# A change to a kernel

A Trainium2 kernel in raw Bass for eight cores. Each change is traced through the code before it is run; then its result is given, and at the end why.

## The inputs

From the reference program:

~~~python
kernel_name = 'mk_sandwich_d1_jaxref_1024_6cc695'
def setup_inputs(seed: int = 0):
    np.random.seed(seed)
    _w = jnp.asarray
    def _L0_attn_setup():
        import jax, jax.numpy as jnp
        import numpy as np
        D_MODEL = 1024
        N_HEADS = 16
        D_HEAD = D_MODEL // N_HEADS
        EPS = 1e-06
        def _phi(x):
            return jax.nn.elu(x) + 1.0
        key = jax.random.key(seed)
        k1, k2, k3 = jax.random.split(key, 3)
        x = jax.random.normal(k1, (4, 4096, D_MODEL), dtype=jnp.float32)
        s = 1.0 / np.sqrt(D_MODEL)
        w_qkv = jax.random.uniform(k2, (3 * D_MODEL, D_MODEL), minval=-s, maxval=s, dtype=jnp.float32)
        w_out = jax.random.uniform(k3, (D_MODEL, D_MODEL), minval=-s, maxval=s, dtype=jnp.float32)
        return {'x': x, 'w_qkv': w_qkv, 'w_out': w_out}
    _L0_attn_in = _L0_attn_setup()
    def _L0_ffn_setup():
        import math
        import jax, jax.numpy as jnp
        import numpy as np
        B, T, D = (4, 4096, 1024)
        H = 16
        HD = D // H
        CAP = int(4096 * 0.125)
        DFF = int(D * 4 * 2 / 3)
        EPS = 1e-06
        def rmsnorm(x, g):
            return x * jax.lax.rsqrt(jnp.mean(x * x, axis=-1, keepdims=True) + EPS) * g
        key = jax.random.key(seed)
        ks = jax.random.split(key, 9)
        s = lambda k, shape: jax.random.normal(k, shape, jnp.float32) * 0.02
        return {'x': jax.random.normal(ks[0], (B, T, D), jnp.float32), 'w_router': s(ks[1], (D,)), 'W_qkv': s(ks[2], (3 * D, D)), 'W_out': s(ks[3], (D, D)), 'g1': jnp.ones((D,), jnp.float32), 'g2': jnp.ones((D,), jnp.float32), 'W1': s(ks[4], (DFF, D)), 'W2': s(ks[5], (DFF, D)), 'W3': s(ks[6], (D, DFF))}
    _L0_ffn_in = _L0_ffn_setup()
    _d = {
        "L0_attn_x": _L0_attn_in["x"],
        "L0_attn_w_qkv": _L0_attn_in["w_qkv"],
        "L0_attn_w_out": _L0_attn_in["w_out"],
        "L0_ffn_w_router": _L0_ffn_in["w_router"],
        "L0_ffn_W_qkv": _L0_ffn_in["W_qkv"],
        "L0_ffn_W_out": _L0_ffn_in["W_out"],
        "L0_ffn_g1": _L0_ffn_in["g1"],
        "L0_ffn_g2": _L0_ffn_in["g2"],
        "L0_ffn_W1": _L0_ffn_in["W1"],
        "L0_ffn_W2": _L0_ffn_in["W2"],
        "L0_ffn_W3": _L0_ffn_in["W3"],
    }
    _x0 = _d["L0_attn_x"]
    _d["L0_attn_x"] = jax.random.normal(jax.random.fold_in(jax.random.key(seed), 1), (16, 2048, 1024), dtype=_x0.dtype)
    del _x0
    return _d
~~~

## The kernel

This version passes the check below. Parts that the changes do not touch are left out, as marked.

~~~python
import contextlib
import numpy as np
import ml_dtypes
import concourse.bass as bass
import concourse.mybir as mybir
from concourse.bass_utils import run_bass_kernel_spmd
from concourse.bass_core_rust import IndirectOffsetOnAxis
# ... lines 8 to 13 stand in the diff
D = 1024
L = 2048
T = 16
DFF = 2730
NFFC = 22
NB = 2
NTI = NB * T
EPS_LN = 1e-5
EPS_RMS = 1e-6
# ... lines 23 to 36 stand in the diff
        return []
# ... lines 38 to 65 left out
    kind, blk, p = key
# ... lines 67 to 106 left out
def build_program():
    nc = bass.Bass("TRN2", target_bir_lowering=False)
    x_in = nc.dram_tensor("x_in", [NB, L, D], F32, kind="ExternalInput")
# ... lines 110 to 119 left out
    wr_in = nc.dram_tensor("wr_in", [128, D], F32, kind="ExternalInput")
    g12_in = nc.dram_tensor("g12_in", [128, 16], F32, kind="ExternalInput")
    c_identb = nc.dram_tensor("c_identb", [128, 128], BF16, kind="ExternalInput")
    c_triu = nc.dram_tensor("c_triu", [128, 128], BF16, kind="ExternalInput")
    c_low = nc.dram_tensor("c_low", [128, 128], BF16, kind="ExternalInput")
# ... lines 125 to 143 stand in the diff
        wq = tkt("wq", [128, 8, 8, 128], BF16)
        wk = tkt("wk", [128, 8, 8, 128], BF16)
        wv = tkt("wv", [128, 8, 1024], BF16)
        wo = tkt("wo", [128, 8, 1024], BF16)
        x_sb = tkt("x_sb", [128, 3, 1024], F32)
        xln = tkt("xln", [128, 2, 1024], BF16)
        xT = tkt("xT", [128, 2, 8, 512], BF16)
        qT = tkt("qT", [128, 2, 8, 512], BF16)
        kT = tkt("kT", [128, 2, 8, 512], BF16)
        vv = tkt("vv", [128, 8, 16, 65], BF16)
        kk = tkt("kk", [128, 2, 1024], BF16)
# ... lines 155 to 163 stand in the diff
        S_sb = tkt("S_sb", [128, 8, 130], BF16)
# ... lines 165 to 171 stand in the diff
        rs2 = tkt("rs2", [128, NTI], F32)
        rs4 = tkt("rs4", [128, NTI], F32)
# ... lines 174 to 193 stand in the diff
        rl2 = sbt("rl2", [128, 8], F32)
        rr2 = sbt("rr2", [128, 8], F32)
        nmx = sbt("nmx", [128, 2, 4, 2, 8], F32)
# ... lines 197 to 200 left out
        mvp = sbt("mvp", [128, 8, 2], F32)
        rlp = sbt("rlp", [128, 8], F32)
        rrp = sbt("rrp", [128, 8], F32)
        offp = sbt("offp", [128, 8], F32)
        xs = sbt("xs", [128, 2, 4, 1024], BF16)
# ... lines 206 to 210 left out
        def slt(name, shape, dt):
            return sel.enter_context(nc.sbuf_tensor(name, shape, dt))
        fwq = slt("fwq_sb", [128, 8, 8, 128], BF16)
# ... lines 214 to 227 stand in the diff
            return ffn.enter_context(nc.sbuf_tensor(name, shape, dt))
        w12 = fft("w12_sb", [128, W12_SLOTS, 8, 128], BF16)
        w3 = fft("w3_sb", [128, NFFC, 1024], BF16)
# ... lines 231 to 249 stand in the diff
        ld_w12 = [sem(f"ld_w12{i}") for i in range(W12_SLOTS)]
        st_sel = [sem(f"st_sel{i}") for i in range(2)]
        v_init = sem("v_init")
        v_mv1, a_rs1, v_xln, p_xt, a_xt = sem("v_mv1"), sem("a_rs1"), sem("v_xln"), sem("p_xt"), sem("a_xt")
        p_qk, a_exp, g_min, v_phi = sem("p_qk"), sem("a_exp"), sem("g_min"), sem("v_phi")
        p_v, a_v, p_kt, a_kk = sem("p_v"), sem("a_v"), sem("p_kt"), sem("a_kk")
        p_at, v_mask, p_o, v_norm = sem("p_at"), sem("v_mask"), sem("p_o"), sem("v_norm")
        p_kv, a_S, p_ot, a_ot = sem("p_kv"), sem("a_S"), sem("p_ot"), sem("a_ot")
        p_wo, a_ao, v_mv2, a_rs2 = sem("p_wo"), sem("a_ao"), sem("v_mv2"), sem("a_rs2")
# ... lines 259 to 265 stand in the diff
        p_sc, a_pt, p_pv, v_fnorm = sem("p_sc"), sem("a_pt"), sem("p_pv"), sem("v_fnorm")
        p_fo, a_fo, p_op, v_op = sem("p_fo"), sem("a_fo"), sem("p_op"), sem("v_op")
        a_rr2, v_hn2, p_h2, v_h2 = sem("a_rr2"), sem("v_hn2"), sem("p_h2"), sem("v_h2")
        p_ffa, a_sil, p_ffg, v_act = sem("p_ffa"), sem("a_sil"), sem("p_ffg"), sem("v_act")
        p_w3, v_xp, v_mvp, a_rrp, v_fin = sem("p_w3"), sem("v_xp"), sem("v_mvp"), sem("a_rrp"), sem("v_fin")
        pa_ctx = contextlib.ExitStack()
        pd = [pa_ctx.enter_context(nc.psum_tensor(f"pd{i}", [128, 512], F32)) for i in range(3)]
        pat = pa_ctx.enter_context(nc.psum_tensor("pat", [128, 2, 512], F32))
        po = pa_ctx.enter_context(nc.psum_tensor("po", [128, 512], F32))
# ... lines 275 to 278 left out
        sc = [ps_ctx.enter_context(nc.psum_tensor(f"sc{i}", [128, 2, 512], F32)) for i in range(2)]
# ... lines 280 to 286 stand in the diff
        def ring_bank(key):
            return pd[RING_NO[key] % 3]
# ... lines 289 to 303 left out
        def done(e, s):
            e.drain().then_inc(s, 1)
        def slot_uses(i, n):
# ... lines 307 to 318 stand in the diff
            return fd[FRING_NO[key] % 2]
# ... lines 320 to 336 left out
        SLOTS = score_order()
# ... lines 338 to 345 left out
        FFN = ffn_order()
        FFN_NO = {key: n for n, key in enumerate(FFN)}
        h1f = h1T[:].bitcast(F32)
        def xp_rows(m):
            return h1f[:, 0, 4 * (m % 2):4 * (m % 2) + 4, :].rearrange("a k e -> a (k e)")
        def fin_rows(m):
            return h1f[:, 1, 4 * (m % 2):4 * (m % 2) + 4, :].rearrange("a k e -> a (k e)")
        def ff_slot(n):
            return ff[(n + 1) % 4]
        def sync_program(e):
            def load_x(n):
                if n >= 3:
                    e.wait_ge(v_xln, n - 2)
# ... lines 359 to 412 stand in the diff
            for p in range(8):
# ... lines 414 to 419 left out
            for k in range(8):
                e.dma_start(out=wo[:, k, :], in_=awo[k]).then_inc(ld_wo, 16)
            def clamp(key):
                m = phi_no(key)
# ... lines 424 to 440 stand in the diff
            for p in range(8):
# ... lines 442 to 447 left out
            def gather(b):
                e.wait_ge(v_selid, b + 1)
                if b:
# ... lines 451 to 459 stand in the diff
                e.dma_start(out=w12[:, i % W12_SLOTS, :, :], in_=w12_in[i].rearrange("a (k e) -> a k e", k=8)
# ... lines 461 to 478 left out
                load_w12(i)
# ... lines 480 to 488 stand in the diff
                    out=out_rows, out_offset=IndirectOffsetOnAxis(selid[:, n:n + 1], 0),
                    in_=fin_rows(n), in_offset=None,
                    element_offset=(n // 4) * L * D).then_inc(st_sel[n % 2], 16)
        def tensor_program(e):
            def claim(key):
                g = RING_NO[key]
                if g >= 3:
                    s, count = ring_read(RING[g - 3])
                    e.wait_ge(s, count)
# ... lines 498 to 504 stand in the diff
                    r = e.matmul(dst[:, k * 128:(k + 1) * 128], xln[:, n % 2, k * 128:(k + 1) * 128], identb[:],
                                 start=True, stop=True, is_transpose=True)
# ... lines 507 to 555 left out
            def scores(j, rnd):
                blk, t = divmod(j, 4)
# ... lines 558 to 563 stand in the diff
                                     kT[64 * s:64 * s + 64, blk % 2, p, t * 128:(t + 1) * 128],
# ... lines 565 to 567 left out
            def attend(j, rnd):
# ... lines 569 to 571 left out
                e.wait_ge(v_mask, 3 * j + rnd + 1)
# ... lines 573 to 591 left out
                for p in pairs:
                    c0 = 65 * (p % 4)
                    for s in range(2):
                        r = e.matmul(pS[p // 4][64 * s:64 * s + 64, c0:c0 + 65],
                                     kk[:, j % 2, p * 128 + 64 * s:p * 128 + 64 * s + 64],
                                     vv[:, slot, 2 * p + s, :], start=(first and p % 4 == 0),
# ... lines 598 to 607 stand in the diff
# ... lines 608 to 619 left out
                for key in g[2:3]:
# ... lines 621 to 626 stand in the diff
                if 0 <= w < NTI:
# ... lines 628 to 636 left out
# ... lines 637 to 643 stand in the diff
                    s, count = f_read(FRING[g - 2])
                    e.wait_ge(s, count)
            def slot_claim(key):
                n = SLOT_NO[key]
                if n >= 2:
                    s, count = slot_read(SLOTS[n - 2])
                    e.wait_ge(s, count)
# ... lines 651 to 866 left out
        def vector_program(e):
            def x_stats(n):
                e.wait_ge(ld_x[n % 3], 16 * slot_uses(n, 3))
                if n:
                    e.wait_ge(v_mv1, n)
# ... lines 872 to 883 stand in the diff
# ... lines 884 to 890 left out
                e.scalar_tensor_tensor(dst[:, blk % 2, p, :], ring_bank(key)[:], 0.0, ee[:, m % 3, :],
                                       ALU.max, ALU.add).then_inc(v_phi, 1)
# ... lines 893 to 900 left out
            def normal(j, rnd):
# ... lines 902 to 911 left out
                e.tensor_tensor(oo[:, j % 2, 128 * pairs[0]:128 * pairs[0] + 64 * nh].rearrange(
                                    "a (h e) -> a h e", e=64),
                                src[:, :, 0:64], bass.AP(den, 0, [[6, 128], [1, nh], [0, 64]]),
                                ALU.mult).then_inc(v_norm, 1)
            def ao_stats(w):
                e.wait_ge(a_ao, 2 * w + 2)
# ... lines 918 to 979 stand in the diff
                if now:
# ... lines 981 to 988 left out
# ... lines 989 to 995 stand in the diff
                if now:
# ... lines 997 to 1049 stand in the diff
                e.tensor_scalar(hn[:, t % 2, :], xs[:, b, t, :], rr1[:, n:n + 1], None, ALU.mult).then_inc(v_hn1, 1)
            def gain(kind, b, t, made, s):
# ... lines 1052 to 1054 left out
                e.tensor_tensor(dst[:, b, :, t * 128:(t + 1) * 128],
                                f_bank16((kind, b, t))[:].rearrange("a (k e) -> a k e", k=8),
                                bass.AP(g12, g0, [[16, 128], [1, 8], [0, 128]]), ALU.mult).then_inc(s, 1)
# ... lines 1058 to 1100 left out
            def last_rows(m):
# ... lines 1102 to 1110 left out
                e.drain()
                for half in range(2):
                    e.bn_stats(bnp[:, 6 * half:6 * half + 6], xp_rows(m)[:, half * 512:half * 512 + 512])
# ... lines 1114 to 1136 stand in the diff
                        gain("h1", b, t - 1, p_h1, v_h1)
                gain("h1", b, 3, p_h1, v_h1)
            for b in range(NB):
# ... lines 1140 to 1165 left out
            second_norm(1, 3)
# ... lines 1167 to 1174 stand in the diff
                e.drain()
# ... lines 1176 to 1182 stand in the diff
# ... lines 1183 to 1201 left out
            def k_copy(j):
# ... lines 1203 to 1205 left out
                e.copy(kk[:, j % 2, :], ring_bank16(("kt", j))[:]).then_inc(a_kk, 1)
            def o_copy(w):
# ... lines 1208 to 1210 left out
# ... lines 1211 to 1219 stand in the diff
                    for s in range(2):
                        e.copy(S_sb[64 * s:64 * s + 64, 4 * m:4 * m + 4, 65 * s:65 * s + 65],
                               pS[m][64 * s:64 * s + 64, 0:260].rearrange("a (p e) -> a p e", e=65)).then_inc(a_S, 1)
            def ao_rstd(z):
                e.wait_ge(v_mv2, z + 1)
# ... lines 1225 to 1237 stand in the diff
                x_spread(n)
            for u in range(NPER):
# ... lines 1240 to 1246 stand in the diff
                for key in g[0:1]:
                    evacuate(key)
                if 0 <= w < NTI:
# ... lines 1250 to 1256 stand in the diff
                for key in g[2:3]:
# ... lines 1258 to 1264 stand in the diff
                if n < NTI:
                    x_spread(n)
                if now:
# ... lines 1268 to 1274 left out
            done(e, token_end)
# ... lines 1276 to 1283 stand in the diff
                e.copy((qfT if kind == "fq" else kfT)[:, b, p, :], f_bank((kind, b, p))[:]).then_inc(a_fqk, 1)
            def fv_copy(b, g):
                t, half = divmod(g, 2)
# ... lines 1287 to 1387 left out
def kernel(L0_attn_x, L0_attn_w_qkv, L0_attn_w_out, L0_ffn_w_router,
# ... lines 1389 to 1401 left out
    consts = dict(
        c_identb=np.eye(128, dtype=np.float32).astype(ml_dtypes.bfloat16),
        c_triu=(rows[:, None] <= rows[None, :]).astype(ml_dtypes.bfloat16),
        c_low=later.T.astype(ml_dtypes.bfloat16),
# ... lines 1406 to 1412 stand in the diff
    def pair_chunks(w):
        n = w.shape[0] // 128
        return np.ascontiguousarray(w.reshape(n, 128, 8, 128).transpose(0, 3, 2, 1)).reshape(n, 128, 1024)
# ... lines 1416 to 1435 left out
        wr_in=np.ascontiguousarray(np.tile(wr[None, :], (128, 1))),
        g12_in=np.ascontiguousarray(np.concatenate(
            [np.asarray(L0_ffn_g1, np.float32).reshape(8, 128).T,
             np.asarray(L0_ffn_g2, np.float32).reshape(8, 128).T], axis=1)),
# ... lines 1440 to 1442 left out
    for core in range(8):
# ... lines 1444 to 1449 left out
~~~

## The check

Each version is built for the chip and then run in the instruction-level simulator with its race detector on. The run must end, and the outputs must be finite and agree with the reference within bounds. A version can fail by a data race, a semaphore race, a deadlock, NaN or inf, wrong values, a read of memory that it has not written, or a refusal by the build. The simulator fills memory that was never written with NaN and refuses most reads of bytes that still belong to an earlier tile. The race detector takes semaphore waits and drains, with what follows from them, as order. Queue order serves between TensorE's matmuls and transposes, except in the row-tile case below; on another engine it does not order a compute instruction's write after an earlier compute instruction's read, whatever the distance. It also counts as data races, when nothing orders them, two engines on one PSUM bank and 32-partition quadrant, reads included; two matmuls from different row tiles of one tiling mode into one bank and quadrant; and two Pool instructions in which different Q7 cores both read or both write the same 16 partitions, the cores being counted from each operand's start partition. A wait on an engine's compute instruction covers its earlier compute instructions. Most reads of SBUF or PSUM bytes last written under another tensor's name are refused, padding included.

## Change 1, to the kernel above

~~~diff
--- before.py
+++ after.py
@@ -8,6 +8,7 @@
 F32 = mybir.dt.float32
 BF16 = mybir.dt.bfloat16
 U32 = mybir.dt.uint32
+F16 = mybir.dt.float16
 ALU = mybir.AluOpType
 ACT = mybir.ActivationFunctionType
 AX = mybir.AxisListType
@@ -23,14 +24,16 @@
 EPS_DEN = 1e-6
 NBLK = NTI // 4
 ROUNDS = ((0, 1, 2), (3, 4, 5), (6, 7))
-LAG_J, LAG_W, LAG_Z = 4, 5, 6
-NPER = NTI + LAG_Z
-XW = 1028
+LAG_J, LAG_W, LAG_Z, LAG_Y = 4, 5, 6, 7
+NPER = NTI + LAG_Y
+SW = 5
+M_X, R_3, G_A, S_W = 0, 2, 3, 4
 KOFF = (0, 512, 896, 1152)
 MAXROUNDS = ((0, 1), (2,), (3,))
 EXPROUNDS = ((0,), (1,), (2, 3))
 N_W12 = 2 * NFFC
 W12_SLOTS = 18
+XR = 4
 def dense_of(u):
     blk, t = divmod(u, 4)
     if blk >= NBLK:
@@ -125,19 +128,24 @@
     c_negq = nc.dram_tensor("c_negq", [128, 128], BF16, kind="ExternalInput")
     c_negk = nc.dram_tensor("c_negk", [128, 128], BF16, kind="ExternalInput")
     c_pick = nc.dram_tensor("c_pick", [128, 1024], BF16, kind="ExternalInput")
-    c_iota512 = nc.dram_tensor("c_iota512", [128, 512], F32, kind="ExternalInput")
+    c_identf = nc.dram_tensor("c_identf", [128, 128], F32, kind="ExternalInput")
+    c_iota512 = nc.dram_tensor("c_iota512", [128, 512], F16, kind="ExternalInput")
     c_idpc = nc.dram_tensor("c_idpc", [128, 32], BF16, kind="ExternalInput")
     out = nc.dram_tensor("out", [NB, L, D], F32, kind="ExternalOutput")
-    x1scr = nc.dram_tensor("x1scr", [NB, L, XW], F32)
-    srow_scr = nc.dram_tensor("srow_scr", [NB, 2048], F32)
+    kept_scr = nc.dram_tensor("kept_scr", [NB, 128, T * SW], F32)
     with contextlib.ExitStack() as ctx:
         def sbt(name, shape, dt):
             return ctx.enter_context(nc.sbuf_tensor(name, shape, dt))
         identb = sbt("identb", [128, 128], BF16)
         triu = sbt("triu", [128, 128], BF16)
+        identf = sbt("identf", [128, 128], F32)
+        low = sbt("low", [128, 128], BF16)
         s_pm = sbt("s_pm", [128, 32], F32)
         selid = sbt("selid", [128, 8], U32)
+        keptid = sbt("keptid", [128, 8], U32)
         sumw = sbt("sumw", [128, 1], F32)
+        cnt = sbt("cnt", [128, T, T + 3], F32)
+        rank = sbt("rank", [128, NB, T], F32)
         tok = contextlib.ExitStack()
         def tkt(name, shape, dt):
             return tok.enter_context(nc.sbuf_tensor(name, shape, dt))
@@ -155,9 +163,9 @@
         at_sb = tkt("at_sb", [128, 2, 8, 128], BF16)
         oo = tkt("oo", [128, 2, 1024], BF16)
         oT = tkt("oT", [128, 2, 1024], BF16)
-        ao = tkt("ao", [128, 2, 1024], F32)
-        xr = tkt("xr", [128, 3, XW], F32)
-        yy = tkt("yy", [128, 2, 1024], F32)
+        ao = tkt("ao", [128, 1024], F32)
+        xr = tkt("xr", [128, XR, 1024], F32)
+        sbc = tkt("sbc", [128, 2048], F32)
         ee = tkt("ee", [128, 3, 512], BF16)
         junk_a = tkt("junk_a", [128, 1024], BF16)
         junk_v = tkt("junk_v", [128, 1024], BF16)
@@ -165,7 +173,7 @@
         wrbc = tkt("wrbc", [128, 1024], F32)
         bn6 = tkt("bn6", [128, 2, 12], F32)
         den = tkt("den", [128, 6], F32)
-        mv1 = tkt("mv1", [128, NTI, 2], F32)
+        kept = tkt("kept", [128, NTI, SW], F32)
         mv2 = tkt("mv2", [128, NTI, 2], F32)
         lnv = tkt("lnv", [128, 4, NTI], F32)
         rs1 = tkt("rs1", [128, NTI], F32)
@@ -174,20 +182,22 @@
         ssq = tkt("ssq", [128, NTI], F32)
         dot = tkt("dot", [128, NTI], F32)
         ga = tkt("ga", [128, NTI], F32)
-        ga1 = tkt("ga1", [128, NTI], F32)
+        neg = tkt("neg", [128, NTI], F32)
+        off = tkt("off", [128, NTI], F32)
         gb = tkt("gb", [128, NTI], F32)
         tok.close()
-        low = sbt("low", [128, 128], BF16)
         negq = sbt("negq", [128, 128], BF16)
         negk = sbt("negk", [128, 128], BF16)
         pick = sbt("pick", [128, 8, 128], BF16)
-        iota512 = sbt("iota512", [128, 512], F32)
+        iota512 = sbt("iota512", [128, 512], F16)
         idpc = sbt("idpc", [128, 16, 2], BF16)
         g12 = sbt("g12", [128, 16], F32)
-        cnt = sbt("cnt", [128, 3, 16], F32)
-        rank = sbt("rank", [128, 16], F32)
         selc = sbt("selc", [128, 8], F32)
-        selv = sbt("selv", [128, 4], F32)
+        selv = sbt("selv", [128, 2, 4], F32)
+        back = sbt("back", [128, 8, SW], F32)
+        k1 = sbt("k1", [128, 8], F32)
+        k2 = sbt("k2", [128, 8], F32)
+        k3 = sbt("k3", [128, 8], F32)
         rl = sbt("rl", [128, 8], F32)
         rr1 = sbt("rr1", [128, 8], F32)
         sq2 = sbt("sq2", [128, 8], F32)
@@ -214,14 +224,12 @@
         fwk = slt("fwk_sb", [128, 8, 8, 128], BF16)
         fwv = slt("fwv_sb", [128, 8, 1024], BF16)
         fwo = slt("fwo_sb", [128, 8, 1024], BF16)
-        xg = slt("xg", [128, 4, XW], F32)
+        xg = slt("xg", [128, 4, 1024], F32)
         kfT = slt("kfT", [128, 2, 8, 512], BF16)
         fv = slt("fv", [128, 2, 4, 16, 65], BF16)
         PT = slt("PT", [128, 2, 2, 1280], BF16)
         of = slt("of", [128, 2, 4, 128], BF16)
-        sbc = slt("sbc", [128, 2048], F32)
         oh = slt("oh", [128, 2, 512], BF16)
-        junk_f = slt("junk_f", [128, 2048], BF16)
         sel.close()
         ffn = contextlib.ExitStack()
         def fft(name, shape, dt):
@@ -231,19 +239,18 @@
         act = fft("act", [128, 2, NFFC, 512], BF16)
         sil = fft("sil", [128, 4, 512], BF16)
         ffn.close()
-        xg2 = sbt("xg2", [128, 8, XW], F32)
+        xg2 = sbt("xg2", [128, 8, 1024], F32)
         def sem(name):
             return ctx.enter_context(nc.semaphore(name))
-        ld_const, ld_late = sem("ld_const"), sem("ld_late")
+        ld_ident, ld_const, ld_late = sem("ld_ident"), sem("ld_const"), sem("ld_late")
         ld_wq = [sem(f"ld_wq{p}") for p in range(8)]
         ld_wk = [sem(f"ld_wk{p}") for p in range(8)]
         ld_wv, ld_wo = sem("ld_wv"), sem("ld_wo")
         ld_x = [sem(f"ld_x{i}") for i in range(3)]
-        ld_xr = [sem(f"ld_xr{i}") for i in range(3)]
-        st_out = [sem(f"st_out{i}") for i in range(2)]
-        st_x1 = [sem(f"st_x1{i}") for i in range(3)]
-        st_srow = [sem(f"st_srow{i}") for i in range(2)]
-        ld_srow = sem("ld_srow")
+        ld_xr = [sem(f"ld_xr{i}") for i in range(XR)]
+        st_out = [sem(f"st_out{i}") for i in range(XR)]
+        st_kept = [sem(f"st_kept{i}") for i in range(NB)]
+        ld_back = [sem(f"ld_back{i}") for i in range(4)]
         ld_xg = [sem(f"ld_xg{i}") for i in range(4)]
         ld_xg2 = [sem(f"ld_xg2{i}") for i in range(8)]
         ld_fv, ld_fo, ld_w3 = sem("ld_fv"), sem("ld_fo"), sem("ld_w3")
@@ -259,7 +266,9 @@
         v_x1, a_rs3, v_ssw, a_rs4 = sem("v_x1"), sem("a_rs3"), sem("v_ssw"), sem("a_rs4")
         v_gab, g_y, v_dot, v_score = sem("v_gab"), sem("g_y"), sem("v_dot"), sem("v_score")
         token_end = sem("token_end")
-        v_count, v_hot, p_sel, v_selid = sem("v_count"), sem("v_hot"), sem("p_sel"), sem("v_selid")
+        p_row, v_row = sem("p_row"), sem("v_row")
+        v_hot, p_sel, v_selid = sem("v_hot"), sem("p_sel"), sem("v_selid")
+        v_k2, v_x1g = sem("v_k2"), sem("v_x1g")
         v_finit, a_rr1, v_hn1, p_h1, v_h1 = sem("v_finit"), sem("a_rr1"), sem("v_hn1"), sem("p_h1"), sem("v_h1")
         p_fqk, a_fqk, p_fv, a_fv = sem("p_fqk"), sem("a_fqk"), sem("p_fv"), sem("a_fv")
         p_max, v_max, v_hl, p_nt, a_nt = sem("p_max"), sem("v_max"), sem("v_hl"), sem("p_nt"), sem("a_nt")
@@ -280,7 +289,7 @@
         pv = ps_ctx.enter_context(nc.psum_tensor("pv", [128, 2, 512], F32))
         ps_ctx.close()
         ff = [ctx.enter_context(nc.psum_tensor(f"ff{i}", [128, 2, 512], F32)) for i in range(4)]
-        x1_rows = x1scr.rearrange("b l d -> (b l) d")
+        kept_rows = kept_scr.rearrange("b p (c i) -> (b p c) i", i=SW)
         out_rows = out.rearrange("b l d -> (b l) d")
         RING = ring_order()
         RING_NO = {key: g for g, key in enumerate(RING)}
@@ -307,12 +316,10 @@
             return i // n + 1
         def token_phase_over(e):
             e.wait_ge(token_end, 3)
-            for s in range(2):
-                e.wait_ge(st_out[s], 16 * (NTI // 2))
-            for s in range(3):
-                e.wait_ge(st_x1[s], 16 * slot_uses(NTI - 3 + (s - NTI) % 3, 3))
+            for s in range(XR):
+                e.wait_ge(st_out[s], 16 * (NTI // XR))
             for b in range(NB):
-                e.wait_ge(st_srow[b], 16 * T)
+                e.wait_ge(st_kept[b], 16)
         FRING = select_ring()
         FRING_NO = {key: g for g, key in enumerate(FRING)}
         def f_bank(key):
@@ -359,54 +366,41 @@
                 e.dma_start(out=x_sb[:, n % 3, :],
                             in_=x_in[n // T, (n % T) * 128:(n % T + 1) * 128, :]).then_inc(ld_x[n % 3], 16)
             def load_residual(z):
-                if z >= 3:
-                    e.wait_ge(st_x1[z % 3], 16 * slot_uses(z - 3, 3))
-                    e.wait_ge(g_y, z - 2)
-                e.dma_start(out=xr[:, z % 3, 0:D],
-                            in_=x_in[z // T, (z % T) * 128:(z % T + 1) * 128, :]).then_inc(ld_xr[z % 3], 16)
+                if z >= XR:
+                    e.wait_ge(st_out[z % XR], 16 * slot_uses(z - XR, XR))
+                e.dma_start(out=xr[:, z % XR, :],
+                            in_=x_in[z // T, (z % T) * 128:(z % T + 1) * 128, :]).then_inc(ld_xr[z % XR], 16)
             def store_default(z):
                 e.wait_ge(g_y, z + 1)
                 e.dma_start(out=out[z // T, (z % T) * 128:(z % T + 1) * 128, :],
-                            in_=yy[:, z % 2, :]).then_inc(st_out[z % 2], 16)
-            def store_x1(z):
-                e.wait_ge(v_gab, z + 1)
-                e.wait_ge(a_rs3, z + 1)
-                e.dma_start(out=x1scr[z // T, (z % T) * 128:(z % T + 1) * 128, :],
-                            in_=xr[:, z % 3, :]).then_inc(st_x1[z % 3], 16)
-            def store_score(z):
-                e.wait_ge(v_score, z + 1)
-                e.dma_start(out=bass.AP(srow_scr, z * 128, [[1, 128], [1, 1]]),
-                            in_=s_pm[:, z:z + 1]).then_inc(st_srow[z // T], 16)
+                            in_=xr[:, z % XR, :]).then_inc(st_out[z % XR], 16)
+            def store_kept(b):
+                e.wait_ge(v_score, 16 * b + 16)
+                e.dma_start(out=kept_scr[b], in_=kept[:, 16 * b:16 * b + 16, :].rearrange("a c i -> a (c i)")
+                            ).then_inc(st_kept[b], 16)
             load_x(0)
-            e.dma_start(out=identb[:], in_=c_identb[:, :]).then_inc(ld_const, 16)
+            e.dma_start(out=identb[:], in_=c_identb[:, :]).then_inc(ld_ident, 16)
             load_x(1)
             load_x(2)
-            for dst, src in ((wrbc, wr_in), (triu, c_triu)):
+            for dst, src in ((wrbc, wr_in), (triu, c_triu), (identf, c_identf), (low, c_low)):
                 e.dma_start(out=dst[:], in_=src[:, :]).then_inc(ld_const, 16)
             for n in range(3, 6):
                 load_x(n)
             for u in range(NPER):
-                n, z = u + 4, u - LAG_Z
+                n, z, y = u + 4, u - LAG_Z, u - LAG_Y
                 if n + 2 < NTI:
                     load_x(n + 2)
+                if 0 <= y < NTI:
+                    store_default(y)
                 if 0 <= z + 1 < NTI:
                     load_residual(z + 1)
-                if z >= 1:
-                    store_score(z - 1)
-                    store_default(z - 1)
-                if z >= 0:
-                    store_x1(z)
-            store_score(NTI - 1)
-            store_default(NTI - 1)
+                if y in (T - 1, NTI - 1):
+                    store_kept(y // T)
             token_phase_over(e)
-            for dst, src in ((low, c_low), (negq, c_negq), (negk, c_negk), (iota512, c_iota512), (g12, g12_in)):
+            for dst, src in ((negq, c_negq), (negk, c_negk), (iota512, c_iota512), (g12, g12_in)):
                 e.dma_start(out=dst[:], in_=src[:, :]).then_inc(ld_late, 16)
             e.dma_start(out=idpc[:], in_=c_idpc.rearrange("a (c i) -> a c i", i=2)).then_inc(ld_late, 16)
             e.dma_start(out=pick[:], in_=c_pick.rearrange("a (p k) -> a p k", p=8)).then_inc(ld_late, 16)
-            for b in range(NB):
-                if b:
-                    e.wait_ge(v_count, b)
-                e.dma_start(out=sbc[:], in_=bass.AP(srow_scr, b * 2048, [[0, 128], [1, 2048]])).then_inc(ld_srow, 16)
             for s in range(2):
                 e.wait_ge(st_sel[s], 16 * 4)
         def gpsimd_program(e):
@@ -424,17 +418,15 @@
                 e.wait_ge(a_exp, m + 1)
                 e.tensor_scalar(ee[:, m % 3, :], ee[:, m % 3, :], 1.0, 0.0, ALU.min, ALU.max).then_inc(g_min, 1)
             def default_rows(z):
-                e.wait_ge(v_gab, z + 1)
-                if z >= 2:
-                    e.wait_ge(st_out[z % 2], 16 * slot_uses(z - 2, 2))
-                e.tensor_scalar(yy[:, z % 2, :], xr[:, z % 3, 0:D], ga1[:, z:z + 1], gb[:, z:z + 1],
+                e.wait_ge(v_dot, z + 1)
+                e.tensor_scalar(xr[:, z % XR, :], xr[:, z % XR, :], kept[:, z, G_A:G_A + 1], gb[:, z:z + 1],
                                 ALU.mult, ALU.add).then_inc(g_y, 1)
             for u in range(NPER):
                 z = u - LAG_Z
                 for key in dense_of(u):
                     if key[0] != "v":
                         clamp(key)
-                if z >= 0:
+                if 0 <= z < NTI:
                     default_rows(z)
             done(e, token_end)
             token_phase_over(e)
@@ -451,9 +443,13 @@
                     e.wait_ge(v_hn1, 4 * b)
                 for t in range(4):
                     e.indirect_dma_start(
-                        out=xg[:, t, :], out_offset=None, in_=x1_rows,
+                        out=back[:, 4 * b + t, :], out_offset=None, in_=kept_rows,
+                        in_offset=IndirectOffsetOnAxis(keptid[:, b * 4 + t:b * 4 + t + 1], 0),
+                        element_offset=b * L * SW).then_inc(ld_back[t], 16)
+                    e.indirect_dma_start(
+                        out=xg[:, t, :], out_offset=None, in_=out_rows,
                         in_offset=IndirectOffsetOnAxis(selid[:, b * 4 + t:b * 4 + t + 1], 0),
-                        element_offset=b * L * XW).then_inc(ld_xg[t], 16)
+                        element_offset=b * L * D).then_inc(ld_xg[t], 16)
             def load_w12(i):
                 if i >= W12_SLOTS:
                     e.wait_ge(p_ffg, FFN_NO[((i - W12_SLOTS) // 2, 1)] + 1)
@@ -480,9 +476,11 @@
             e.wait_ge(p_ffg, len(FFN))
             for n in range(8):
                 e.indirect_dma_start(
-                    out=xg2[:, n, :], out_offset=None, in_=x1_rows,
+                    out=xg2[:, n, :], out_offset=None, in_=out_rows,
                     in_offset=IndirectOffsetOnAxis(selid[:, n:n + 1], 0),
-                    element_offset=(n // 4) * L * XW).then_inc(ld_xg2[n], 16)
+                    element_offset=(n // 4) * L * D).then_inc(ld_xg2[n], 16)
+            for n in range(8):
+                e.wait_ge(ld_xg2[n], 16)
             for n in range(8):
                 e.wait_ge(v_fin, n + 1)
                 e.indirect_dma_start(
@@ -498,7 +496,7 @@
             def x_transpose(n):
                 e.wait_ge(v_xln, n + 1)
                 if n == 0:
-                    e.wait_ge(ld_const, 16 * 3)
+                    e.wait_ge(ld_ident, 16)
                 claim(("xt", n))
                 dst = ring_bank16(("xt", n))
                 for k in range(8):
@@ -558,6 +556,8 @@
                 e.wait_ge(v_phi, 16 * (blk + 1))
                 if 3 * j + rnd:
                     e.wait_ge(v_mask, 3 * j + rnd)
+                if rnd == 0 and j > LAG_Y - LAG_J:
+                    e.wait_ge(v_row, j - (LAG_Y - LAG_J))
                 for i, p in enumerate(ROUNDS[rnd]):
                     for s in range(2):
                         r = e.matmul(pat[:, s, i * 128:(i + 1) * 128],
@@ -598,10 +598,20 @@
                                      stop=(p % 4 == 3), skip_group_check=True)
                 if rnd == 2:
                     r.then_inc(p_kv, 1)
+            def score_row(y):
+                j = y + LAG_Y - LAG_J
+                e.wait_ge(v_score, y + 1)
+                e.wait_ge(v_mask, min(3 * j + 2, 3 * NTI))
+                if y == 0:
+                    e.wait_ge(ld_const, 16 * 4)
+                else:
+                    e.wait_ge(v_row, y)
+                e.matmul(pat[:, 1, 384:512], bass.AP(s_pm, y, [[NTI, 128], [0, 128]]), identf[:],
+                         start=True, stop=True, is_transpose=True).then_inc(p_row, 1)
             for n in range(4):
                 x_transpose(n)
             for u in range(NPER):
-                n, j, w = u + 4, u - LAG_J, u - LAG_W
+                n, j, w, y = u + 4, u - LAG_J, u - LAG_W, u - LAG_Y
                 g = dense_of(u)
                 now = 0 <= j < NTI
                 if now:
@@ -621,6 +631,9 @@
                     dense(key)
                 if now:
                     attend(j, 1)
+                if 0 <= y < NTI:
+                    score_row(y)
+                if now:
                     scores(j, 2)
                 for key in g[3:4]:
                     dense(key)
@@ -637,7 +650,7 @@
                 for key in g[5:6]:
                     dense(key)
             token_phase_over(e)
-            e.wait_ge(ld_late, 16 * 7)
+            e.wait_ge(ld_late, 16 * 6)
             def f_claim(key):
                 g = FRING_NO[key]
                 if g >= 2:
@@ -872,12 +885,12 @@
                 for c in range(2):
                     e.bn_stats(bn6[:, 0, 6 * c:6 * c + 6], x_sb[:, n % 3, 512 * c:512 * c + 512])
                 e.drain()
-                e.bn_aggr(mv1[:, n, :], bn6[:, 0, :]).then_inc(v_mv1, 1)
+                e.bn_aggr(kept[:, n, M_X:M_X + 2], bn6[:, 0, :]).then_inc(v_mv1, 1)
             def x_normal(n):
                 e.wait_ge(a_rs1, n + 1)
                 if n >= 2:
                     e.wait_ge(p_xt, n - 1)
-                e.tensor_scalar(xln[:, n % 2, :], x_sb[:, n % 3, :], mv1[:, n, 0:1], rs1[:, n:n + 1],
+                e.tensor_scalar(xln[:, n % 2, :], x_sb[:, n % 3, :], kept[:, n, M_X:M_X + 1], rs1[:, n:n + 1],
                                 ALU.subtract, ALU.mult).then_inc(v_xln, 1)
             def phi(key):
                 if key[0] == "v":
@@ -918,62 +931,85 @@
                 if w:
                     e.wait_ge(v_mv2, w)
                 for c in range(2):
-                    e.bn_stats(bn6[:, 1, 6 * c:6 * c + 6], ao[:, w % 2, 512 * c:512 * c + 512])
+                    e.bn_stats(bn6[:, 1, 6 * c:6 * c + 6], ao[:, 512 * c:512 * c + 512])
                 e.drain()
                 e.bn_aggr(mv2[:, w, :], bn6[:, 1, :]).then_inc(v_mv2, 1)
             def residual(z):
-                row = xr[:, z % 3, :]
+                row = xr[:, z % XR, :]
                 e.wait_ge(a_rs2, z + 1)
-                if z >= 3:
-                    e.wait_ge(st_x1[z % 3], 16 * slot_uses(z - 3, 3))
-                e.tensor_tensor(row[:, D + 2:D + 3], mv2[:, z, 0:1], rs2[:, z:z + 1], ALU.mult)
-                e.drain()
-                e.scalar_tensor_tensor(row[:, D:D + 1], mv1[:, z, 0:1], -1.0, row[:, D + 2:D + 3],
+                e.tensor_tensor(off[:, z:z + 1], mv2[:, z, 0:1], rs2[:, z:z + 1], ALU.mult)
+                e.drain()
+                e.scalar_tensor_tensor(neg[:, z:z + 1], kept[:, z, M_X:M_X + 1], -1.0, off[:, z:z + 1],
                                        ALU.mult, ALU.subtract)
-                e.wait_ge(ld_xr[z % 3], 16 * slot_uses(z, 3))
-                e.scalar_tensor_tensor(row[:, 0:D], ao[:, z % 2, :], rs2[:, z:z + 1], row[:, 0:D],
-                                       ALU.mult, ALU.add).then_inc(v_x1, 1)
+                e.wait_ge(ld_xr[z % XR], 16 * slot_uses(z, XR))
+                e.scalar_tensor_tensor(row, ao[:], rs2[:, z:z + 1], row, ALU.mult, ALU.add).then_inc(v_x1, 1)
             def second_var(z):
-                r3 = xr[:, z % 3, D + 1:D + 2]
+                r3 = kept[:, z, R_3:R_3 + 1]
                 e.wait_ge(a_rs3, z + 1)
-                e.scalar_tensor_tensor(xr[:, z % 3, D + 3:D + 4], ssq[:, z:z + 1], r3, r3,
+                e.scalar_tensor_tensor(kept[:, z, S_W:S_W + 1], ssq[:, z:z + 1], r3, r3,
                                        ALU.mult, ALU.mult).then_inc(v_ssw, 1)
             def default_gains(z):
-                row = xr[:, z % 3, :]
                 e.wait_ge(a_rs4, z + 1)
-                e.tensor_tensor(ga[:, z:z + 1], row[:, D + 1:D + 2], rs4[:, z:z + 1], ALU.mult)
-                e.drain()
-                e.tensor_scalar(ga1[:, z:z + 1], ga[:, z:z + 1], 1.0, None, ALU.add)
-                e.scalar_tensor_tensor(gb[:, z:z + 1], ga[:, z:z + 1], row[:, D:D + 1], row[:, D + 2:D + 3],
+                e.tensor_tensor(ga[:, z:z + 1], kept[:, z, R_3:R_3 + 1], rs4[:, z:z + 1], ALU.mult)
+                e.drain()
+                e.tensor_scalar(kept[:, z, G_A:G_A + 1], ga[:, z:z + 1], 1.0, None, ALU.add)
+                e.scalar_tensor_tensor(gb[:, z:z + 1], ga[:, z:z + 1], neg[:, z:z + 1], off[:, z:z + 1],
                                        ALU.mult, ALU.subtract).then_inc(v_gab, 1)
             def score_product(z):
-                e.scalar_tensor_tensor(junk_v[:], xr[:, z % 3, 0:D], 1.0, wrbc[:], ALU.mult, ALU.mult,
+                e.scalar_tensor_tensor(junk_v[:], xr[:, z % XR, :], 1.0, wrbc[:], ALU.mult, ALU.mult,
                                        accum_out=dot[:, z:z + 1]).then_inc(v_dot, 1)
             def score(z):
-                row = xr[:, z % 3, :]
                 e.wait_ge(v_dot, z + 1)
-                e.scalar_tensor_tensor(dot[:, z:z + 1], row[:, D:D + 1], sumw[:], dot[:, z:z + 1],
+                e.scalar_tensor_tensor(dot[:, z:z + 1], neg[:, z:z + 1], sumw[:], dot[:, z:z + 1],
                                        ALU.mult, ALU.add)
                 e.drain()
-                e.tensor_tensor(s_pm[:, z:z + 1], dot[:, z:z + 1], row[:, D + 1:D + 2], ALU.mult).then_inc(v_score, 1)
+                e.tensor_tensor(s_pm[:, z:z + 1], dot[:, z:z + 1], kept[:, z, R_3:R_3 + 1], ALU.mult
+                                ).then_inc(v_score, 1)
+            def row_copy(y):
+                t = y % T
+                e.wait_ge(p_row, y + 1)
+                e.tensor_copy(sbc[:, 128 * t:128 * t + 128], pat[:, 1, 384:512]).then_inc(v_row, 1)
+            def count(y):
+                b, t = divmod(y, T)
+                row = sbc[:, 128 * t:128 * t + 128]
+                s_col = s_pm[:, y:y + 1]
+                e.wait_ge(v_row, y + 1)
+                for c in range(t + 1):
+                    e.tensor_scalar(junk_v[:, 128 * (c % 8):128 * (c % 8) + 128], row, s_pm[:, 16 * b + c:16 * b + c + 1],
+                                    None, ALU.is_gt, ALU.add, accum_out=cnt[:, c, t:t + 1])
+                    if c % 8 == 7:
+                        e.drain()
+                e.drain()
+                e.scalar_tensor_tensor(junk_v[:, 0:128], row, s_col, low[:], ALU.is_equal, ALU.mult,
+                                       accum_out=cnt[:, t, T:T + 1])
+                for half in range(2):
+                    width = min(t - 8 * half, 8) * 128
+                    if width > 0:
+                        e.drain()
+                        e.tensor_scalar(junk_v[:, 0:width], sbc[:, 1024 * half:1024 * half + width], s_col, None,
+                                        ALU.is_ge, ALU.add, accum_out=cnt[:, t, T + 1 + half:T + 2 + half])
+                e.drain()
+                if t == T - 1:
+                    e.tensor_reduce(rank[:, b, :], cnt[:], AX.X, ALU.add)
+                    e.drain()
             e.memset(vv[:, :, :, 64:65], 1.0)
             e.memset(S_sb[:], 0.0)
-            e.memset(xr[:, :, D:XW], 0.0).then_inc(v_init, 1)
+            e.memset(cnt[:], 0.0).then_inc(v_init, 1)
             x_stats(0)
             for n in range(4):
                 x_stats(n + 1)
                 x_normal(n)
                 if n == 0:
-                    e.wait_ge(ld_const, 16 * 3)
+                    e.wait_ge(ld_const, 16 * 4)
                     e.reduce_sum(sumw[:], wrbc[:], AX.X)
                     e.drain()
             for u in range(NPER):
-                n, j, w, z = u + 4, u - LAG_J, u - LAG_W, u - LAG_Z
+                n, j, w, z, y = u + 4, u - LAG_J, u - LAG_W, u - LAG_Z, u - LAG_Y
                 g = dense_of(u)
                 now = 0 <= j < NTI
                 if now:
                     mask(j, 0)
-                if z >= 0:
+                if 0 <= z < NTI:
                     residual(z)
                 for key in g[0:1]:
                     phi(key)
@@ -989,7 +1025,9 @@
                 if now:
                     normal(j, 1)
                     mask(j, 2)
-                if z >= 0:
+                if 0 <= y < NTI:
+                    row_copy(y)
+                if 0 <= z < NTI:
                     second_var(z)
                 for key in g[3:4]:
                     phi(key)
@@ -997,53 +1035,52 @@
                     normal(j, 2)
                 for key in g[4:6]:
                     phi(key)
-                if z >= 0:
+                if 0 <= z < NTI:
                     default_gains(z)
                     score_product(z)
                 if 0 <= w < NTI:
                     ao_stats(w)
-                if z >= 0:
+                if 0 <= z < NTI:
                     score(z)
                 if n + 1 < NTI:
                     x_stats(n + 1)
+                if 0 <= y < NTI:
+                    count(y)
             done(e, token_end)
             token_phase_over(e)
-            def count_above(b):
-                e.wait_ge(ld_srow, 16 * (b + 1))
-                for c in range(16):
-                    s_col = s_pm[:, 16 * b + c:16 * b + c + 1]
-                    if c:
-                        e.tensor_scalar(junk_f[:, 0:128 * c], sbc[:, 0:128 * c], s_col, None, ALU.is_ge, ALU.add,
-                                        accum_out=cnt[:, 0, c:c + 1])
-                    e.tensor_scalar(junk_f[:, 128 * c:2048], sbc[:, 128 * c:2048], s_col, None, ALU.is_gt, ALU.add,
-                                    accum_out=cnt[:, 1, c:c + 1])
-                    e.drain()
-                    e.scalar_tensor_tensor(junk_f[:, 0:128], sbc[:, 128 * c:128 * c + 128], s_col, low[:],
-                                           ALU.is_equal, ALU.mult, accum_out=cnt[:, 2, c:c + 1])
-                    e.drain()
-                e.tensor_tensor(rank[:], cnt[:, 0, :], cnt[:, 1, :], ALU.add)
-                e.drain()
-                e.tensor_tensor(rank[:], rank[:], cnt[:, 2, :], ALU.add).then_inc(v_count, 1)
-                e.drain()
             def one_hot(b):
                 for c in range(16):
                     if 16 * b + c >= 2:
                         e.wait_ge(p_sel, 16 * b + c - 1)
-                    e.tensor_scalar(oh[:, c % 2, :], iota512[:], rank[:, c:c + 1], None, ALU.is_equal
+                    e.tensor_scalar(oh[:, c % 2, :], iota512[:], rank[:, b, c:c + 1], None, ALU.is_equal
                                     ).then_inc(v_hot, 1)
                 e.wait_ge(p_sel, 16 * b + 16)
                 e.tensor_copy(selc[:], pv[:, 0, 0:8])
                 e.drain()
-                e.scalar_tensor_tensor(selv[:], bass.AP(selc, 1, [[8, 128], [2, 4]]), 128.0,
-                                       bass.AP(selc, 0, [[8, 128], [2, 4]]), ALU.mult, ALU.add)
-                e.drain()
-                e.tensor_copy(selid[:, 4 * b:4 * b + 4], selv[:]).then_inc(v_selid, 1)
+                for i in range(2):
+                    e.scalar_tensor_tensor(selv[:, i, :], bass.AP(selc, 1 - i, [[8, 128], [2, 4]]), (128.0, 16.0)[i],
+                                           bass.AP(selc, i, [[8, 128], [2, 4]]), ALU.mult, ALU.add)
+                e.drain()
+                e.tensor_copy(keptid[:, 4 * b:4 * b + 4], selv[:, 1, :])
+                e.tensor_copy(selid[:, 4 * b:4 * b + 4], selv[:, 0, :]).then_inc(v_selid, 1)
+            def undo_gains(b):
+                for t in range(4):
+                    e.wait_ge(ld_back[t], 16 * (b + 1))
+                n = 4 * b
+                e.reciprocal(k2[:, n:n + 4], back[:, n:n + 4, G_A])
+                e.drain()
+                e.tensor_tensor(k1[:, n:n + 4], k2[:, n:n + 4], back[:, n:n + 4, R_3], ALU.mult)
+                e.tensor_tensor(k3[:, n:n + 4], k2[:, n:n + 4], back[:, n:n + 4, M_X], ALU.mult)
+                e.drain()
+                e.tensor_tensor(k3[:, n:n + 4], back[:, n:n + 4, M_X], k3[:, n:n + 4], ALU.subtract
+                                ).then_inc(v_k2, 1)
+                e.drain()
             def first_norm(b, t):
                 n = 4 * b + t
                 e.wait_ge(ld_xg[t], 16 * (b + 1))
                 e.wait_ge(a_rr1, n + 1)
-                e.tensor_scalar(xs[:, b, t, :], xg[:, t, 0:D], xg[:, t, D:D + 1], xg[:, t, D + 1:D + 2],
-                                ALU.add, ALU.mult)
+                e.tensor_scalar(xs[:, b, t, :], xg[:, t, :], back[:, n, M_X:M_X + 1], k1[:, n:n + 1],
+                                ALU.subtract, ALU.mult)
                 e.drain()
                 if n >= 2:
                     e.wait_ge(p_h1, n - 1)
@@ -1114,23 +1151,25 @@
                 e.drain()
                 e.bn_aggr(mvp[:, m, :], bnp[:]).then_inc(v_mvp, 1)
                 e.wait_ge(a_rrp, m + 1)
-                e.wait_ge(ld_xg2[m], 16)
-                e.scalar_tensor_tensor(offp[:, m:m + 1], mvp[:, m, 0:1], rrp[:, m:m + 1], xg2[:, m, D + 2:D + 3],
-                                       ALU.mult, ALU.add)
+                e.tensor_tensor(offp[:, m:m + 1], mvp[:, m, 0:1], rrp[:, m:m + 1], ALU.mult)
                 if m >= 2:
                     e.wait_ge(st_sel[m % 2], 16 * slot_uses(m - 2, 2))
-                e.scalar_tensor_tensor(fin_rows(m), xp_rows(m), rrp[:, m:m + 1], xg2[:, m, 0:D],
+                e.wait_ge(v_x1g, m + 1)
+                e.scalar_tensor_tensor(fin_rows(m), xp_rows(m), rrp[:, m:m + 1], xg2[:, m, :],
                                        ALU.mult, ALU.add)
                 e.drain()
                 e.tensor_scalar(fin_rows(m), fin_rows(m), offp[:, m:m + 1], None,
                                 ALU.subtract).then_inc(v_fin, 1)
+            def residual_again(m):
+                e.wait_ge(ld_xg2[m], 16)
+                e.tensor_scalar(xg2[:, m, :], xg2[:, m, :], k2[:, m:m + 1], k3[:, m:m + 1],
+                                ALU.mult, ALU.add).then_inc(v_x1g, 1)
             e.memset(fv[:, :, :, :, 64:65], 1.0)
-            e.memset(cnt[:, 0, 0:1], 0.0)
             e.memset(hl[:], 0.0).then_inc(v_finit, 1)
-            e.wait_ge(ld_late, 16 * 7)
+            e.wait_ge(ld_late, 16 * 6)
             for b in range(NB):
-                count_above(b)
                 one_hot(b)
+                undo_gains(b)
                 for t in range(4):
                     first_norm(b, t)
                     if t:
@@ -1167,8 +1206,12 @@
             gain("h2", 1, 3, p_h2, v_h2)
             for n in range(len(FFN)):
                 gate(n)
+            residual_again(0)
+            residual_again(1)
             for m in range(8):
                 last_rows(m)
+                if m + 2 < 8:
+                    residual_again(m + 2)
         def scalar_program(e):
             def inv_sqrt(dst, src, tmp, scale, eps, s):
                 e.activation(tmp, src, ACT.Ln, bias=float(eps), scale=scale)
@@ -1176,7 +1219,7 @@
                 e.activation(dst, tmp, ACT.Exp, scale=-0.5).then_inc(s, 1)
             def x_rstd(n):
                 e.wait_ge(v_mv1, n + 1)
-                inv_sqrt(rs1[:, n:n + 1], mv1[:, n, 1:2], lnv[:, 0, n:n + 1], 1.0, EPS_LN, a_rs1)
+                inv_sqrt(rs1[:, n:n + 1], kept[:, n, M_X + 1:M_X + 2], lnv[:, 0, n:n + 1], 1.0, EPS_LN, a_rs1)
             def x_spread(n):
                 e.wait_ge(p_xt, n + 1)
                 blk, t = divmod(n, 4)
@@ -1211,9 +1254,9 @@
                 e.copy(oT[:, w % 2, :], ring_bank16(("ot", w))[:]).then_inc(a_ot, 1)
             def ao_copy(w, half):
                 e.wait_ge(p_wo, 2 * w + half + 1)
-                if w >= 2 and half == 0:
-                    e.wait_ge(v_x1, w - 1)
-                e.copy(ao[:, w % 2, 512 * half:512 * half + 512], ring_bank(("wo", w, half))[:]).then_inc(a_ao, 1)
+                if w and half == 0:
+                    e.wait_ge(v_x1, w)
+                e.copy(ao[:, 512 * half:512 * half + 512], ring_bank(("wo", w, half))[:]).then_inc(a_ao, 1)
             def state_copy(j):
                 e.wait_ge(p_kv, j + 1)
                 for m in range(2):
@@ -1225,13 +1268,13 @@
                 inv_sqrt(rs2[:, z:z + 1], mv2[:, z, 1:2], lnv[:, 1, z:z + 1], 1.0, EPS_LN, a_rs2)
             def x1_square(z):
                 e.wait_ge(v_x1, z + 1)
-                e.activation(junk_a[:], xr[:, z % 3, 0:D], ACT.Square, bias=xr[:, z % 3, D:D + 1],
+                e.activation(junk_a[:], xr[:, z % XR, :], ACT.Square, bias=neg[:, z:z + 1],
                              accum_out=ssq[:, z:z + 1])
                 e.drain()
-                inv_sqrt(xr[:, z % 3, D + 1:D + 2], ssq[:, z:z + 1], lnv[:, 2, z:z + 1], 1.0 / D, EPS_LN, a_rs3)
+                inv_sqrt(kept[:, z, R_3:R_3 + 1], ssq[:, z:z + 1], lnv[:, 2, z:z + 1], 1.0 / D, EPS_LN, a_rs3)
             def second_rstd(z):
                 e.wait_ge(v_ssw, z + 1)
-                inv_sqrt(rs4[:, z:z + 1], xr[:, z % 3, D + 3:D + 4], lnv[:, 3, z:z + 1], 1.0 / D, EPS_LN, a_rs4)
+                inv_sqrt(rs4[:, z:z + 1], kept[:, z, S_W:S_W + 1], lnv[:, 3, z:z + 1], 1.0 / D, EPS_LN, a_rs4)
             e.wait_ge(v_init, 1)
             for n in range(4):
                 x_rstd(n)
@@ -1240,7 +1283,7 @@
                 n, j, w, z = u + 4, u - LAG_J, u - LAG_W, u - LAG_Z
                 g = dense_of(u)
                 now = 0 <= j < NTI
-                if z >= 0:
+                if 0 <= z < NTI:
                     ao_rstd(z)
                 if n < NTI:
                     x_rstd(n)
@@ -1250,7 +1293,7 @@
                     o_copy(w)
                 for key in g[1:2]:
                     evacuate(key)
-                if z >= 0:
+                if 0 <= z < NTI:
                     x1_square(z)
                 if 0 <= w < NTI:
                     ao_copy(w, 0)
@@ -1258,7 +1301,7 @@
                     evacuate(key)
                 for key in g[3:4]:
                     evacuate(key)
-                if z >= 0:
+                if 0 <= z < NTI:
                     second_rstd(z)
                 if 0 <= w < NTI:
                     ao_copy(w, 1)
@@ -1276,8 +1319,8 @@
             token_phase_over(e)
             def first_rstd(b, t):
                 n = 4 * b + t
-                e.wait_ge(ld_xg[t], 16 * (b + 1))
-                inv_sqrt(rr1[:, n:n + 1], xg[:, t, D + 3:D + 4], rl[:, n:n + 1], 1.0 / D, EPS_RMS, a_rr1)
+                e.wait_ge(ld_back[t], 16 * (b + 1))
+                inv_sqrt(rr1[:, n:n + 1], back[:, n, S_W:S_W + 1], rl[:, n:n + 1], 1.0 / D, EPS_RMS, a_rr1)
             def qk_copy(kind, b, p):
                 n = 16 * b + 2 * p + (kind == "fk")
                 e.wait_ge(p_fqk, n + 1)
@@ -1406,7 +1449,8 @@
         c_negq=np.where(later, np.float32(-1e30), np.float32(0)).astype(ml_dtypes.bfloat16),
         c_negk=np.where(later.T, np.float32(-1e30), np.float32(0)).astype(ml_dtypes.bfloat16),
         c_pick=pick.reshape(128, 1024).astype(ml_dtypes.bfloat16),
-        c_iota512=np.tile(np.arange(512, dtype=np.float32)[None, :], (128, 1)),
+        c_identf=np.eye(128, dtype=np.float32),
+        c_iota512=np.tile(np.arange(512, dtype=np.float16)[None, :], (128, 1)),
         c_idpc=idpc.reshape(128, 32).astype(ml_dtypes.bfloat16),
     )
     aw = np.asarray(L0_attn_w_qkv, np.float32)
~~~

### Trace

**Step 1. Hunks in order.**
- Constants: F16, LAG_Y=7, NPER=39, SW=5, XR=4.
- DRAM: `c_identf`, fp16 iota; `kept_scr` replaces `x1scr` and `srow_scr`.
- SBUF: `identf`, `low`, `keptid`, `cnt` [T,19] and `rank` [NB,T] become persistent. `ao` is single, `xr` has four slots, `sbc` joins the token phase, `kept` replaces `mv1`, and `neg`, `off`, `back`, `k1` to `k3` are new. `xg` and `xg2` have 1024 columns.
- Semaphores: `ld_ident`, `st_out[4]`, `st_kept`, `ld_back`, `p_row`, `v_row`, `v_k2`, `v_x1g`.
- Sync: `store_default` from `xr`; `store_kept`.
- Pool: in-place `default_rows`; gathers from `out` and `kept_scr`.
- PE: `score_row` into `pat[:, 1, 384:512]`.
- DVE: `row_copy`, `count`, `undo_gains`, `residual_again`.
- ACT: operands renamed; bounds on z.

**Step 2. Does the token phase fit?** Bytes per partition. Weights 65536; x_sb 12288; xln 4096; xT, qT, kT 49152; vv 16640; kk, at_sb, oo, oT, ao 20480; xr 16384; sbc 8192; ee 3072; two junks 4096; S_sb 2080; wrbc 4096; bn6, den, kept, mv2, lnv 1528; nine [NTI] columns 1152. That is 208792. The persistent ones before it are identb, triu, low 768, identf 512, s_pm 128, ids 64, sumw 4, cnt 1216, rank 128, or 2820. The total is 211612 against about 208 KiB, leaving about 1,200 for small padding. It fits. The select region loses sbc and junk_f (12288) and stays at 129280, near ffn's 131072; before, it was above 141000. The persistent growth is under 1 KiB, so the old peak covers both.

**Step 3. The xr slots.** Residual z=0 uses slot 0. `load_residual(4)` waits `st_out[0]` ≥ 16, after store 0. For z=31, slot 3, the wait is 16·slot_uses(27,4)=112. The final wait is 16·8=128, and each slot has eight stores. Pool overwrites xr in place after `e.wait_ge(v_dot, z + 1)`. The readers are `x1_square`, whose a_rs3 DVE awaited in `second_var`, and `score_product`, which increments v_dot. `score(z)` reads only dot, neg, sumw and kept. `gb` and G_A precede v_dot on DVE, and the wait covers earlier instructions. Store z waits g_y z+1. Nothing is unordered.

**Step 4. Single ao.** `ao_copy(w,0)` waits v_x1 ≥ w, so residual(w−1) has finished, and with it the earlier ao_stats(w−1). Could this lock? At u=10, w=5, z=4: ACT has already waited v_x1 ≥ 5 in `x1_square(4)`, the same value. At u=36, w=31, z=30, the residual still exists. No new cycle arises.

**Step 5. score_row in the shared bank.** At u=7, y=0, j=3. PE has run attend(3,1). score_row waits v_mask ≥ 11, so both earlier masks of j=3 are done with `pat`. It writes columns 384 to 511; scores use at most 0 to 383. Then scores(3,2) writes bank 1 again. Can `row_copy(0)` read during that? On DVE it stands after `mask(j, 2)`, which consumes scores(3,2); its wait line is left out, but a mask must follow its scores. The next writer is scores(4,0): `e.wait_ge(v_row, j - (LAG_Y - LAG_J))` gives v_row ≥ 1. At a middle trip, u=20, y=13, j=16: scores(17,0) waits v_row ≥ 14, which is row_copy(13). At u=36 to 38, y=29 to 31, there are no scores; score_row waits v_mask ≥ 96 and v_row ≥ y. The bank conflict is excluded.

The transpose's `start=True` clears written-bits over the bank but no data, as the Trainium skill's PSUM page says. Score matmuls are single products over 64 rows, so no open sum suffers. The 64-row tiles and the 128-row tile are of different modes, in PE queue order, besides the mask wait.

**Step 6. Operand of score_row.** `bass.AP(s_pm, y, [[NTI, 128], [0, 128]])` steps one row of 32 in dim 0, and zero along the free dimension. The output is out[i,j]=s[j], fp32 to fp32. `identf` is loaded under `ld_const` ≥ 64 (wrbc, triu, identf, low make four). s_pm column y follows v_score y+1. Is it exact? The transpose mode passes its fp32 data; the equality tests depend on it. The Trainium skill does not say whether a zero step on the stationary operand is refused; this leaves a little doubt.

**Step 7. Does v_score create a cycle?** PE at u waits score(u−7), at the end of DVE's trip u−1. That needs only PE's trip u−1: phi of g[4:6], ao of w. DVE's row_copy at u needs p_row, issued before scores(j,2), and mask(j,2) follows. ACT's second_rstd waits v_ssw after row_copy; nothing earlier on PE needs it. Sync issues residual z at trip u−1 after store u−8, which Pool made at u−2. The chain advances.

**Step 8. count.** t=0: one is_gt into cnt[0,0], a drain, then the tie count into [0,16]. t=9: c=0..7 fill junk_v slots 0 to 7, drain, c=8,9 reuse 0 and 1, drain, tie, drain, width 1024, drain, width 128. t=15: widths 1024 and 896, then the reduction over 19 columns. Cells with c>t remain zero from the memset, drained since by x_stats. For batch 1 every used cell is overwritten, and sbc rows 0..t are of batch 1. junk_v's earlier writer, score_product, is covered by score's wait on v_dot. The rank equals the old formula.

**Step 9. Kept rows.** store_kept(0) at u=22 waits v_score ≥ 16; all five columns are written by then. Row index is b·2048+p·16+c. selid is 128·selc1+selc0, so selc0=p; keptid uses AP offset 0 times 16 plus offset 1 = 16p+c. The offset b·L·5 is right. keptid precedes selid's v_selid. Gather 1 waits v_hn1 ≥ 4, after the batch-0 waits on `ld_back`, so those counts are not mixed.

**Step 10. Algebra.** y=G·xr+(G−1)·neg−off with neg=−mx−off gives y=G(xr−off)−(G−1)mx. Hence x1=y/G+mx−mx/G, which is k2, k3; and (y−mx)·r3/G is first_norm. G=1+positive, so the reciprocal is safe. offp drops off, since x1 already holds it. The undo_gains steps are drained between uses.

**Step 11. The end.** xg2 is 32768 bytes, inside w12 (36864) at the same base, and loads follow p_ffg of all gates. Scatters to `out` wait all eight `ld_xg2`. last_rows(m) waits v_x1g m+1, with residual_again running two ahead. fp16 holds 0 to 511 exactly. `ld_late` receives 4+2=6, and its two printed waits ask 6. x_transpose waits `ld_ident`.

**Step 12. Weighing.** No fault was found. The riskiest new access is `row_copy` reading PSUM bank 1 of `pat` between PE writers. It is closed by its place after mask(j,2) and by the v_row wait in `scores`. Residual doubt lies in the zero-step fp32 transpose and in unprinted lines. The forecast is a pass.

Verdict before the run: it passes the check (chance of passing: 84 in 100).

### Result

The version passed the check. It also gave the right result on a Trainium2 chip.

## Why change 1 passed

A near version failed with a data race:

~~~text
PsumBankConflict: PSUM bank conflict (core 0): DVE READ(pat) and the earlier PE WRITE(pat) both use PSUM bank 4, partitions 0-31, and nothing orders them: the earlier instruction is PE instruction #751 and engine DVE is only synchronized with PE instructions through #750.
Prior Instruction I-1231 :  PE Matmult out=[dt.float32@pat_set+896:[[1024, 128], [1, 128]]] in=[dt.float32@identf_set:[[128, 128], [1, 128]], dt.float32@s_pm_set:[[32, 128], [0, 128]]] start_tensor_calc=True stop_tensor_calc=True is_transpose=True tile_size=(128, 128) tile_position=(0, 0)  update:S[p_row]++1
[cut]
~~~

From that version to this one:

~~~diff
--- before.py
+++ after.py
@@ -557,4 +557,6 @@
                 if 3 * j + rnd:
                     e.wait_ge(v_mask, 3 * j + rnd)
+                if rnd == 0 and j > LAG_Y - LAG_J:
+                    e.wait_ge(v_row, j - (LAG_Y - LAG_J))
                 for i, p in enumerate(ROUNDS[rnd]):
                     for s in range(2):
@@ -598,5 +600,7 @@
                     r.then_inc(p_kv, 1)
             def score_row(y):
+                j = y + LAG_Y - LAG_J
                 e.wait_ge(v_score, y + 1)
+                e.wait_ge(v_mask, min(3 * j + 2, 3 * NTI))
                 if y == 0:
                     e.wait_ge(ld_const, 16 * 4)
@@ -628,7 +632,8 @@
                 if now:
                     attend(j, 1)
-                    scores(j, 2)
                 if 0 <= y < NTI:
                     score_row(y)
+                if now:
+                    scores(j, 2)
                 for key in g[3:4]:
                     dense(key)
~~~

The weak place is PSUM bank 4, `pat[:, 1, ...]`. It is shared by the PE score matmuls, the new transpose and two DVE readers, the masks and `row_copy`. The deciding rule is in the message and on the PSUM skill page: two engines on one bank and quadrant must be ordered, whatever the columns.

In the near version `score_row` followed `scores(j, 2)` and had no wait on `v_mask`. The DVE was synchronized through PE #750, likely the last matmul of `scores(j, 2)`. The transpose is later, and the message prints it with `update:S[p_row]++1`. The DVE read is likely `mask(j, 2)`; the message does not name it.

Now the transpose comes first. `e.wait_ge(v_mask, min(3 * j + 2, 3 * NTI))` puts the masks of rounds 0 and 1 before it. `scores(j, 2)` follows on PE, so the wait for those scores in front of `mask(j, 2)` (in left-out lines) covers the transpose too. `row_copy` comes after that mask, so both PE writers are finished.

The next writer, `scores(j + 1, 0)`, is held by `e.wait_ge(v_row, j - (LAG_Y - LAG_J))`. Without that wait, in the trips after the last `dense`, completion of `mask(j, 2)` would admit it beside `row_copy`. No run shows that second race alone (not run).

The trace in hindsight. The forecast was right. Step 5 decided it: for y=0, j=3 it has `v_mask` ≥ 11, then the transpose, `scores(3,2)`, `mask(3,2)`, `row_copy(0)`, and `scores(4,0)` behind `v_row` ≥ 1. The mask's wait on its scores rested on left-out lines, as step 5 says. Step 6's doubt is settled: the message prints `s_pm_set:[[32, 128], [0, 128]]` as an operand of a built matmul, and this version passed the check and gave the right result on the chip. The runs also bear out that the space fits and that no wait cycle exists.

To carry over. When a write is added to spare columns of a PSUM bank that another engine also reads, check every reader of the whole bank on both sides of the write. A reader whose wait covers only an earlier PE instruction is unordered with the new one, unless the new one waits for that reader.
